# A change to a kernel

A Trainium2 kernel in raw Bass. Each change is traced through the code before it is run; then its result is given, and at the end why.

## The inputs

The reference program's inputs, by name, type and shape:

~~~text
L0_attn_x: float32 [16, 256, 256]
L0_attn_W_in: float32 [9248, 256]
L0_attn_conv_w: float32 [512, 1, 4]
L0_attn_conv_b: float32 [512]
L0_attn_A_log: float32 [32]
L0_attn_D_param: float32 [512]
L0_attn_dt_bias: float32 [32]
L0_attn_W_out: float32 [256, 512]
L0_ffn_gate_w: float32 [8, 256]
L0_ffn_w_up: float32 [704, 256]
L0_ffn_w_gate: float32 [704, 256]
L0_ffn_w_down: float32 [256, 704]
L0_ffn_up_A: float32 [8, 16, 256]
L0_ffn_up_B: float32 [8, 704, 16]
L0_ffn_gate_A: float32 [8, 16, 256]
L0_ffn_gate_B: float32 [8, 704, 16]
L0_ffn_down_A: float32 [8, 16, 704]
L0_ffn_down_B: float32 [8, 256, 16]
~~~

## The kernel

This version passes the check below. Parts that the changes do not touch are left out, as marked.

~~~python
import math
from contextlib import ExitStack
import concourse.bass as bass
from concourse import mybir
F32 = mybir.dt.float32
F32R = mybir.dt.float32r
ACT = mybir.ActivationFunctionType
ALU = mybir.AluOpType
AX_X = mybir.AxisListType.X
P = 128
SEQS, SEQ, DM = 16, 256, 256
TOK = SEQS * SEQ
TILES = TOK // P
KT = DM // P
H, HD, N = 32, 16, 128
DI = H * HD
CT = DI // P
TAPS = 4
GH = 4
GROUPS = H // GH
GCH = GH * HD
PH = 2
PCH = PH * HD
CPS = SEQ // P
BLK = 512
NBLK = TOK // BLK
TPB = BLK // P
E, R = 8, 16
HID = 704
HT = (HID + P - 1) // P
HP = HT * P
FULL = HID // P
LAST = HID - FULL * P
EPS = 1e-5
LORA_ALPHA = 2.0
NEG = -1.0e30
def f32(ap):
    return ap.bitcast(F32)
class Scope:
# ... lines 40 to 42 left out
    def sb(self, name, shape, dt=F32):
        return self.ctx.enter_context(self.nc.sbuf_tensor(f"{self.stage}_{name}", shape, dt))
    def bank(self, name):
        return self.ctx.enter_context(self.nc.psum_tensor(f"{self.stage}_{name}", [P, 512], F32))
    def sem(self, name):
        made = self.nc.alloc_semaphore(f"{self.stage}_{name}")
        self.over.append(made)
        return made
def three_passes(pe, out, wh, wl, xh, xl, start, stop, skip=False):
    pe.matmul(out, wh, xh, start=start, stop=False, skip_group_check=skip)
    pe.matmul(out, wh, xl, start=False, stop=False, skip_group_check=skip)
    return pe.matmul(out, wl, xh, start=False, stop=stop, skip_group_check=skip)
def at_least(eng, sem, value):
    if not isinstance(value, int) or value > 0:
        eng.wait_ge(sem, value)
def finish_moments(v, st, mean, rstd, stats_done, step, var_ready, root_done, rstd_done):
# ... lines 59 to 64 left out
    v.tensor_tensor(st[:, :, 0], st[:, :, 2], st[:, :, 5], ALU.add).then_inc(step, 1)
    v.wait_ge(step, 5)
    v.scalar_tensor_tensor(rstd[:], st[:, :, 0], 1.0 / DM, rstd[:], ALU.mult, ALU.add).then_inc(step, 1)
    v.wait_ge(step, 6)
    v.tensor_scalar(rstd[:], rstd[:], EPS, None, ALU.add).then_inc(var_ready, 1)
    v.wait_ge(root_done, 1)
    v.reciprocal(rstd[:], rstd[:]).then_inc(rstd_done, 1)
    v.wait_ge(rstd_done, 1)
def stage_heads(nc, d, keep):
# ... lines 74 to 79 stand in the diff
        VSTEP = 2 * PCH + HD
        LW = SEQ + P
        ncumT = sc.sb("cumT", [P, TILES, H])
# ... lines 83 to 85 left out
        w_h = [sc.sb(f"w_h{j}", [P, KT, 2 * N], F32R) for j in range(GH)]
        w_l = [sc.sb(f"w_l{j}", [P, KT, 2 * N], F32R) for j in range(GH)]
        bc = [sc.sb(f"bc{k}", [P, 2, 2, BLK], F32R) for k in range(2)]
        with ExitStack() as later:
            sl = Scope(nc, later, "hd")
            cum = [sl.sb("cum0", [P, GH, BLK])]
# ... lines 92 to 101 left out
        with ExitStack() as later:
# ... lines 103 to 106 left out
            wgate = Weights(sl, "gate", [
# ... lines 108 to 111 left out
        with ExitStack() as later:
# ... lines 113 to 116 left out
            yst = [sl.sb(f"yst{k}", [PCH, BLK]) for k in range(4)]
# ... lines 118 to 126 left out
        st = sc.sb("st", [P, TILES, 6])
        PAD = TAPS - 1
        vbuf = [sc.sb(f"vbuf{k}", [P, PAD + SEQ]) for k in range(2)]
        shift = sc.sb("shift", [P, TILES])
        taps = sc.sb("taps", [P, CT, TAPS])
        conv_b = sc.sb("conv_b", [P, CT])
        dt_bias = sc.sb("dt_bias", [2 * H, 1])
        a_log, na = sc.sb("a_log", [2 * H, 1]), sc.sb("na", [2 * H, 1])
        d_param = sc.sb("d_param", [PCH, GH // PH, GROUPS])
        ps_t = sc.bank("ps_t")
        ps_v = [[sc.bank(f"ps_v{k}{b}") for b in range(2)] for k in range(2)]
        ps_dt = sc.bank("ps_dt")
        ps_o = [sc.bank(f"ps_o{k}") for k in range(2)]
        ps_p = [ps_t, ps_v[0][0]]
        ps_c = [ps_v[0][1], ps_dt]
        ps_y = [ps_v[1][0], ps_v[1][1]]
        PB = 2
        x_in = [sc.sem(f"x_in{c}") for c in range(8)]
        stats_done, step, var_ready, root_done, rstd_done, norm_ready = (
            sc.sem(n) for n in ("stats_done", "step", "var_ready", "root_done", "rstd_done", "norm_ready"))
        small_in, pad_ready = sc.sem("small_in"), sc.sem("pad_ready")
        xn0_ready, xn1_ready, tr_done, xhi_done, xlo_done = (
            sc.sem(n) for n in ("xn0_ready", "xn1_ready", "tr_done", "xhi_done", "xlo_done"))
        v_done, acc_done, vbuf_done, dt_done, dt_evac, conv_step, pconv_step, silu_done = (
            sc.sem(n) for n in ("v_done", "acc_done", "vbuf_done", "dt_done", "dt_evac", "conv_step",
# ... lines 152 to 157 left out
        az_done, ex_done, ln_done, sp_done, ld_done, cum_done, cumtr_done, cumT_done = (
# ... lines 159 to 161 left out
        const_in, zeroed = sc.sem("const_in"), sc.sem("zeroed")
# ... lines 163 to 166 left out
        y_out = [sc.sem(f"y_out{k}") for k in range(4)]
# ... lines 168 to 170 left out
        p_done, bh_done, bl_done, c_done = (sc.sem(n) for n in ("p_done", "bh_done", "bl_done", "c_done"))
# ... lines 172 to 178 left out
        PARTS = (slice(0, CUT), slice(CUT, TILES))
        SLOTS = SEQS + 1
        MIDSLOT = 10
# ... lines 182 to 187 stand in the diff
        def chunk(c):
            return slice(c * W, (c + 1) * W)
        def place(t):
            i = t // GH
            return i, i // NBLK, i % NBLK, t % GH
# ... lines 193 to 197 left out
        def _(sp):
# ... lines 199 to 223 left out
            def load(i):
# ... lines 225 to 234 left out
                for s in range(2):
                    sp.dma_start(vst[k][:, CPS * s:CPS * (s + 1), :],
                                 d["val"][2 * q + s, :, :, g * GCH:(g + 1) * GCH]).then_inc(v_in[k], 16)
            def load_vT(i):
                g, q, k = i // NBLK, i % NBLK, i % 2
                at_least(sp, yhi_done, 2 * (i - 1))
# ... lines 241 to 252 stand in the diff
                             (a_log, "a_log")):
                sp.dma_start(dst[:], d[src]).then_inc(small_in, 16)
# ... lines 255 to 295 left out
        def _(pool):
# ... lines 297 to 325 left out
            def diag(k, part):
                row = GH * VSTEP
# ... lines 328 to 372 left out
        def _(pe):
# ... lines 374 to 455 left out
            def value(t, s, c, low):
                i, g, q, j = place(t)
                bank = ps_y[t // PH % 2]
# ... lines 459 to 502 left out
            def values(t):
# ... lines 504 to 506 left out
                for s in range(2):
                    for c in range(CPS):
# ... lines 509 to 514 stand in the diff
                if t == 0:
                    pe.wait_ge(cumT_done, CPS)
# ... lines 517 to 519 left out
                if t in (4, 10, 15):
                    c = (4, 10, 15).index(t) + 1
# ... lines 522 to 531 stand in the diff
                act.wait_ge(var_ready, part + 1)
                act.activation(rstd[:, PARTS[part]], rstd[:, PARTS[part]], ACT.Sqrt).then_inc(root_done, 1)
            def normalise(s):
                t = s * CPS
                act.wait_ge(norm_ready, 1 if t < CUT else 2)
                at_least(act, tr_done, s - 1)
                act.activation(xn[s % 2][:, 0, :], x_sb[:, t, :], ACT.Identity, bias=shift[:, t:t + 1],
                               scale=rstd[:, t:t + 1]).then_inc(xn0_ready, 1)
# ... lines 540 to 549 left out
            def step_sizes(n):
                act.wait_ge(dt_done, n + 1)
                rows = slice(H * (n % 2), H * (n % 2 + 1))
# ... lines 553 to 628 left out
            for t in range(UNITS + 1):
                if t < UNITS:
# ... lines 631 to 637 left out
                    act.activation(bc[t % 2][:, 0, 1, :], ps_p[(2 * t + 1) % PB][:], ACT.Copy).then_inc(bh_done, 1)
# ... lines 639 to 641 left out
                        exponential(0)
                    if t in (2, 3):
# ... lines 644 to 649 stand in the diff
                        act.wait_ge(mt_done, 2 * (t - 1) + s + 1)
                        act.activation(m_h[(t - 1) % 2][:, s, :], ps_c[s][:, 0:LW], ACT.Copy).then_inc(mh_done, 1)
# ... lines 652 to 656 left out
                if t == 7:
                    for c in range(2, CH):
                        decay_ln(c)
                if t in (8, 12):
                    decay_scale(t // 4)
# ... lines 662 to 668 stand in the diff
                for t in range(first, end):
                    if t % 4 == 0:
                        v.wait_ge(x_in[t // 4], 16)
                    v.bn_stats(st[:, t, :], x_sb[:, t, :]).then_inc(stats_done, 1)
# ... lines 673 to 777 left out
            for t in range(UNITS + 1):
                if t < UNITS:
                    i, g, q, j = place(t)
                    for b in range(2):
                        v.wait_ge(bh_done, 2 * t + b + 1)
                        v.tensor_tensor(bc[t % 2][:, 1, b, :], ps_p[(2 * t + b) % PB][:], f32(bc[t % 2][:, 0, b, :]),
                                        ALU.subtract).then_inc(bl_done, 1)
                    if t in (2, 3):
# ... lines 786 to 791 stand in the diff
                        v.wait_ge(c_done, 2 * (t - 1) + s + 1)
                        v.tensor_tensor(ps_c[s][:, 0:LW], ps_c[s][:, 0:LW], dec[(t - 1) % 3][:, s, :], ALU.mult
# ... lines 794 to 797 left out
                    for s in range(2):
                        v.wait_ge(mh_done, 2 * (t - 1) + s + 1)
                        v.tensor_tensor(m_l[(t - 1) % 2][:, s, :], ps_c[s][:, 0:LW], f32(m_h[(t - 1) % 2][:, s, :]),
                                        ALU.subtract).then_inc(ml_done, 1)
                if t in (0, 7, 11):
                    decay_softplus((0, 7, 11).index(t) + 1)
                if t in (2, 9, 13):
                    decay_scan((2, 9, 13).index(t) + 1)
                if t in (4, 11, 15):
                    decay_rows((4, 11, 15).index(t) + 1, ps_o[0][:, 0:SEQ])
# ... lines 808 to 814 stand in the diff
        self.raws = [sc.sb(f"{name}_{label}", list(hi.shape)) for label, hi, _, _ in items]
        self.loaded = [sc.sem(f"{name}_{label}_loaded") for label, _, _, _ in items]
        self.zeroed, self.hi_done, self.lo_done = (
            sc.sem(f"{name}_{n}") for n in ("zeroed", "hi_done", "lo_done"))
    def zero(self, pool):
        for raw in self.raws:
            pool.memset(raw[:], 0.0).then_inc(self.zeroed, 1)
# ... lines 822 to 826 left out
    def split_hi(self, act, first=0, end=None):
        for i, (_, hi, _, loads) in list(enumerate(self.items))[first:end]:
            act.wait_ge(self.loaded[i], 16 * len(loads))
            act.activation(hi[:], self.raws[i][:], ACT.Copy).then_inc(self.hi_done, 1)
    def split_lo(self, eng):
        for i, (_, hi, lo, _) in enumerate(self.items):
            eng.wait_ge(self.hi_done, i + 1)
            eng.tensor_tensor(lo[:], self.raws[i][:], f32(hi[:]), ALU.subtract).then_inc(self.lo_done, 1)
class StagedWeights:
    def __init__(self, sc, name, items, raws):
        self.items, self.raws = items, raws
        self.names = [label for label, _, _, _ in items]
        self.loaded = [sc.sem(f"{name}_{label}_loaded") for label in self.names]
        self.hi_done, self.lo_done = (sc.sem(f"{name}_{n}") for n in ("hi_done", "lo_done"))
# ... lines 841 to 844 left out
    def split_hi(self, act, label):
        i = self.names.index(label)
        _, hi, _, loads = self.items[i]
        act.wait_ge(self.loaded[i], 16 * len(loads))
        act.activation(hi, self.raws[label], ACT.Copy).then_inc(self.hi_done, 1)
    def split_lo(self, eng, label):
        i = self.names.index(label)
        _, hi, lo, _ = self.items[i]
        eng.wait_ge(self.hi_done, i + 1)
        eng.tensor_tensor(lo, self.raws[label], f32(hi), ALU.subtract).then_inc(self.lo_done, 1)
class Routing:
# ... lines 856 to 868 left out
        self.lg = tile(P, TILES, E)
# ... lines 870 to 879 left out
        self.small_in, self.step, self.top_done, self.hot_done, self.topT_done, self.hotT_done = (
            sc.sem(n) for n in ("small_in", "step", "top_done", "hot_done", "topT_done", "hotT_done"))
# ... lines 882 to 886 left out
    def find(self, v, p, r):
# ... lines 888 to 891 left out
        best, lg, cand, step = self.best_of[:, on], self.lg[:, on, :], self.cand[:, 0:tiles, :], self.step
# ... lines 893 to 910 left out
    def turn(self, pe, p, top_at, hot_at):
        pe.wait_ge(self.top_done, 2 * (p + 1))
        for c in range(CPS):
            last = pe.transpose(top_at[:, c * P:(c + 1) * P], self.top[p][:, c, :, :].rearrange("p r s -> p (r s)"),
                                self.ident)
        last.then_inc(self.topT_done, 1)
        pe.wait_ge(self.hot_done, 2 * (p + 1))
        for i, g in enumerate(self.groups(p)):
            last = pe.transpose(hot_at[:, i * P:(i + 1) * P],
                                self.hot[:, g * 8:(g + 1) * 8, :, :].rearrange("p t r e -> p (t r e)"), self.ident)
        last.then_inc(self.hotT_done, 1)
    def highest(self, v, p, top_at):
        v.wait_ge(self.topT_done, p + 1)
        v.tensor_reduce(self.mx[p], top_at, AX_X, ALU.max).then_inc(self.mx_step, 1)
        v.wait_ge(self.mx_step, p + 1)
        v.tensor_scalar(self.mx[p], self.mx[p], -1.0, None, ALU.mult).then_inc(self.mx_done, 1)
    def soften(self, act, p, top_at, hot_at):
        act.wait_ge(self.mx_done, p + 1)
        act.activation(self.soft[p], top_at, ACT.Exp, bias=self.mx[p], accum_out=self.tot[p]).then_inc(self.soft_exp, 1)
        act.wait_ge(self.hotT_done, p + 1)
# ... lines 931 to 951 left out
def stage_back(nc, d, keep, expert_items, routing):
    with ExitStack() as ctx:
        sc = Scope(nc, ctx, "bk")
        xh, xl, wg_h, wg_l = (keep[n] for n in ("xh", "xl", "wg_h", "wg_l"))
        msk0, wbc0 = keep["msk0"], keep["wbc0"]
        ident, rank, lg = routing.ident, routing.rank, routing.lg
# ... lines 958 to 960 left out
        raw_a, raw_b = sc.sb("raw_a", [P, 2048]), sc.sb("raw_b", [P, 1536])
        def two(tile, at, a, b):
# ... lines 963 to 972 left out
        gaps = (raw_b[:, HID:HP], raw_b[:, HP + FULL * P:HP + HID])
# ... lines 974 to 976 left out
        yb = [sc.sb(f"yb{k}", [P, CT, BLK]) for k in range(2)]
        sg = [sc.sb(f"sg{ct}", [P, BLK]) for ct in range(CT)]
        u_h = [sc.sb(f"u_h{k}", [P, CT, BLK], F32R) for k in range(2)]
        u_l = [sc.sb(f"u_l{k}", [P, CT, BLK], F32R) for k in range(2)]
        x_sb = [sc.sb(f"x{k}", [P, TPB, DM]) for k in range(2)]
        xn = sc.sb("xn", [P, TPB, DM])
# ... lines 983 to 994 stand in the diff
        g_done, sg_done, u_done, uh_done, ul_done, o_done, x_done, stats_done, moment_step = (
            sc.sem(n) for n in ("g_done", "sg_done", "u_done", "uh_done", "ul_done", "o_done", "x_done",
                                "stats_done", "moment_step"))
        var_ready, root_done, rstd_done, xn_ready, tr_done, hi_done, lo_done = (
            sc.sem(n) for n in ("var_ready", "root_done", "rstd_done", "xn_ready", "tr_done", "hi_done", "lo_done"))
        l_done, lT_done, lt_done, lg_done, zeroed, first_in = (
            sc.sem(n) for n in ("l_done", "lT_done", "lt_done", "lg_done", "zeroed", "first_in"))
        LASTSTEP = NBLK + 3
        block = ctx.enter_context(nc.Block())
        def live(n):
            return 0 <= n < NBLK
        def place(m):
# ... lines 1007 to 1029 stand in the diff
            sp.dma_start(ident, d["ident"]).then_inc(routing.small_in, 16)
# ... lines 1031 to 1037 stand in the diff
                    m = s - 2
                    sp.wait_ge(x_done, 2 * (m + 1))
                    sp.dma_start(d["x1"][:, m * TPB:(m + 1) * TPB, :], x_sb[m % 2][:]).then_inc(x1_out[m % 2], 16)
                    if live(s):
                        load_x(s)
                if s in LOADS:
                    labels, last, count = LOADS[s]
                    sp.wait_ge(last.lo_done, count)
# ... lines 1046 to 1055 left out
                if s == 8:
                    sp.wait_ge(routing.out, routing.stored(0))
                    for r in range(2):
                        sp.dma_start(msk0[:, r, :], d["hot"][r * E:(r + 1) * E, 0:BLK].unsqueeze(1)
                                     .broadcast_to([E, R, BLK])).then_inc(first_in, 16)
                    sp.dma_start(wbc0[:], d["soft"][:, 0:BLK].partition_broadcast(P)).then_inc(first_in, 16)
            sp.wait_ge(first_in, 48)
            for k in range(2):
                sp.wait_ge(x1_out[k], 16 * (NBLK // 2))
                sp.wait_ge(x2_out[k], 32 * ((NBLK - k) // 2))
        @block.tensor
        def _(pe):
# ... lines 1068 to 1074 stand in the diff
                                            kt == 0, kt == KT - 1)
                    last.then_inc(g_done, 1)
            def project_out(m):
# ... lines 1078 to 1083 stand in the diff
                    for q in (2 * b, 2 * b + 1):
                        tok = slice(q * P, (q + 1) * P)
                        for ct in range(CT):
                            last = three_passes(pe, ps_o[b][:, (q % 2) * DM:(q % 2 + 1) * DM],
# ... lines 1088 to 1090 left out
            def turn(m):
                if m == 0:
                    pe.wait_ge(routing.small_in, 32)
                pe.wait_ge(xn_ready, m + 1)
                at_least(pe, lo_done, m)
                for kt in range(KT):
                    for q in range(TPB):
                        last = pe.transpose(ps_t[kt][:, q * P:(q + 1) * P], xn[:, q, kt * P:(kt + 1) * P], ident)
                last.then_inc(tr_done, 1)
            def logits(m):
# ... lines 1101 to 1108 left out
                last.then_inc(l_done, 1)
            def turn_logits(m):
                pe.wait_ge(lT_done, m + 1)
                at_least(pe, lg_done, m)
                if m == 3:
                    pe.wait_ge(routing.soft_exp, 1)
                    pe.wait_ge(routing.hot_copied, 1)
                for q in range(TPB):
# ... lines 1117 to 1154 stand in the diff
                        act.wait_ge(u_done, CT * s + ct + 1)
                        act.activation(u_h[s % 2][:, ct, :], yb[s % 2][:, ct, :], ACT.Copy).then_inc(uh_done, 1)
                if s == 1:
# ... lines 1158 to 1163 stand in the diff
                if live(s - 2):
                    m = s - 2
# ... lines 1166 to 1171 left out
                    last.then_inc(hi_done, 1)
                if s >= NBLK:
                    for label in SPLITS.get(s, ()):
                        expert_w.split_hi(act, label)
        @block.gpsimd
        def _(pool):
            for part in (raw_b[:, 0:KT * P], *gaps):
                pool.memset(part, 0.0).then_inc(zeroed, 1)
# ... lines 1180 to 1187 stand in the diff
                    expert_w.split_lo(pool, label)
        @block.vector
        def _(v):
            def low(s, ct):
                v.wait_ge(uh_done, CT * s + ct + 1)
# ... lines 1193 to 1204 left out
            def residual(m):
                k = m % 2
                v.wait_ge(x_in[k], 16 * (m // 2 + 1))
                for b in range(2):
                    v.wait_ge(o_done, 2 * m + b + 1)
                    two = x_sb[k][:, 2 * b:2 * b + 2, :]
                    v.tensor_tensor(two, ps_o[b][:].rearrange("p (q d) -> p q d", q=2), two, ALU.add).then_inc(x_done, 1)
# ... lines 1212 to 1240 stand in the diff
                if live(s - 2):
                    normalise(s - 2)
# ... lines 1243 to 1249 left out
                if live(s - 1):
                    residual(s - 1)
# ... lines 1252 to 1260 stand in the diff
EXPERT_WEIGHTS = (("bu", [HP], 1, 0), ("bg", [HP], 1, 768), ("au", [KT, P], 0, 0), ("ag", [KT, P], 0, 256),
                  ("wu", [KT, HP], 0, 512), ("wg", [KT, FULL * P], 1, 1536), ("da", [HT, P], 1, 2816),
                  ("wd", [HT, DM], 0, 2048), ("db", [DM], 1, 3584))
def expert_weights(xh, xl, d):
    w = {}
    for name, shape, half, at in EXPERT_WEIGHTS:
        for part, place in (("h", xh), ("l", xl)):
# ... lines 1268 to 1288 left out
def stage_experts(nc, d, w, keep, routing):
    with ExitStack() as ctx:
        sc = Scope(nc, ctx, "ffn")
# ... lines 1292 to 1295 left out
        x2h = [keep["x2h0"], sc.sb("x2h1", [P, KT, BLK], F32R)]
        x2l = [keep["x2l0"], sc.sb("x2l1", [P, KT, BLK], F32R)]
# ... lines 1298 to 1308 left out
        mix_h, mix_l = (sc.sb(n, [P, HT, BLK], F32R) for n in ("mix_h", "mix_l"))
        z_f = [keep["late"][:, r * BLK:(r + 1) * BLK] for r in range(2)]
        z_h, z_l = sc.sb("z_h", [P, BLK], F32R), sc.sb("z_l", [P, BLK], F32R)
        ps_u = [sc.bank(f"ps_u{j}") for j in range(2)]
        ps_g = [sc.bank(f"ps_g{j}") for j in range(2)]
        ps_d = [sc.bank(f"ps_d{r}") for r in range(2)]
        ps_a = [sc.bank(f"ps_a{b}") for b in range(2)]
        top_at = ps_d[0][0:4 * (NBLK - routing.PARTS[1][0]), 0:SEQ]
        hot_at = ps_d[1][:, 0:len(routing.groups(1)) * P]
        x2_in, msk_in, w_in, x1_in, out_done = (
            [sc.sem(f"{n}{k}") for k in range(2)] for n in ("x2_in", "msk_in", "w_in", "x1_in", "out_done"))
        ax_done, mdif_done, amf_done, amh_done, aml_done = (
            sc.sem(n) for n in ("ax_done", "mdif_done", "amf_done", "amh_done", "aml_done"))
        ug0_done, ug1_done, s0_done, s1_done, p0_done, p1_done = (
            sc.sem(n) for n in ("ug0_done", "ug1_done", "s0_done", "s1_done", "p0_done", "p1_done"))
        chf_done, chh_done, chl_done, mixf_done, mixh_done, mixl_done, da_done = (
            sc.sem(n) for n in ("chf_done", "chh_done", "chl_done", "mixf_done", "mixh_done", "mixl_done",
                                "da_done"))
        zp_done, zf_done, zh_done, zl_done, fin_done, fin_evac = (
# ... lines 1328 to 1334 left out
        def gate_of(h):
            h %= HT
            return ps_g[h % 2][LAST:2 * LAST, :] if h == FULL else ps_g[h % 2][:]
        def up_of(h):
            h %= HT
# ... lines 1340 to 1350 stand in the diff
                for h in range(HT):
                    step(n, h, k)
# ... lines 1353 to 1359 left out
        def live(n, end):
            return not isinstance(n, int) or 0 <= n < end
# ... lines 1362 to 1403 left out
        def _(pe):
            def a_x(n, k):
                at_least(pe, x2_in[k], 16 * (n + k))
                for b, (w_h, w_l) in enumerate(((au_h, au_l), (ag_h, ag_l))):
                    at_least(pe, fin_evac, 2 * (n - 2) + b + 1)
                    at_least(pe, amf_done, 4 * n)
                    for kt in range(KT):
# ... lines 1411 to 1427 stand in the diff
                if h == 5 and live(n + 1, NBLK):
                    a_x(n + 1, 1 - k)
                hid = slice(h * P, (h + 1) * P)
                if live(c, STEPS):
# ... lines 1432 to 1441 left out
                    for out, w_h, w_l, b_h, b_l, a, read in () if h == FULL else (
# ... lines 1443 to 1445 left out
                        for kt in range(KT):
                            three_passes(pe, out[:], w_h[:, kt, hid], w_l[:, kt, hid],
                                         x2h[k][:, kt, :], x2l[k][:, kt, :], kt == 0, False)
                        pe.wait_ge(aml_done, 4 * n + a + 1)
# ... lines 1450 to 1459 stand in the diff
                    prev = slice(hh * P, (hh + 1) * P)
                    pe.wait_ge(p0_done, c)
# ... lines 1462 to 1561 left out
        def _(v):
# ... lines 1563 to 1574 left out
            def step(n, h, k):
# ... lines 1576 to 1606 left out
                if h == 4 and live(n - 1, NBLK):
                    m, kk = n - 1, 1 - k
                    v.wait_ge(x1_in[kk], 8 * (m - kk) + 16)
                    for b in range(2):
                        v.wait_ge(fin_done, 2 * m + b + 1)
                        two = xo[kk][:, 2 * b:2 * b + 2, :]
# ... lines 1613 to 1635 left out
def program(nc, d):
    before = len(Scope.over)
    with ExitStack() as whole:
        sm = Scope(nc, whole, "m")
        keep = {"xh": sm.sb("xh", [P, KT, TOK], F32R), "xl": sm.sb("xl", [P, KT, TOK], F32R)}
        for n in ("wg_h", "wg_l"):
            keep[n] = sm.sb(n, [P, KT, DI], F32R)
        with ExitStack() as ctx:
            sc = Scope(nc, ctx, "k")
            keep.update(mean=sc.sb("mean", [P, TILES]), rstd=sc.sb("rstd", [P, TILES]))
            stage_heads(nc, d, keep)
        nc.clear_and_free_semaphores(Scope.over[before:])
        nc.all_engine_barrier()
        keep.update(x2h0=sm.sb("x2h0", [P, KT, BLK], F32R), x2l0=sm.sb("x2l0", [P, KT, BLK], F32R),
                    msk0=sm.sb("msk0", [P, 2, BLK]), wbc0=sm.sb("wbc0", [P, 2, BLK]), late=sm.sb("late", [P, 4 * BLK]))
# ... lines 1651 to 1654 left out
def kernel(**inputs):
# ... lines 1656 to 1688 left out
    }
    nc = bacc.Bacc("TRN2", target_bir_lowering=False, num_devices=1)
# ... lines 1691 to 1697 stand in the diff
    d["out"] = nc.dram_tensor("out", [SEQS, SEQ, DM], F32, kind="ExternalOutput").ap()
    program(nc, d)
    r = run_bass_kernel_spmd(nc, [arrays], core_ids=[0])
    return r.results[0]["out"]
~~~

## The check

Each version is built for the chip and then run in the instruction-level simulator with its race detector on. The run must end, and the outputs must be finite and agree with the reference within bounds. A version can fail by a data race, a semaphore race, a deadlock, NaN or inf, wrong values, a read of memory that it has not written, or a refusal by the build. The simulator fills memory that was never written with NaN and refuses most reads of bytes that still belong to an earlier tile.

## Change 1, to the kernel above

~~~diff
--- before.py
+++ after.py
@@ -74,6 +74,7 @@
     with ExitStack() as ctx:
         sc = Scope(nc, ctx, "hd")
         mean, rstd, xh, xl = (keep[n] for n in ("mean", "rstd", "xh", "xl"))
+        wg_h, wg_l = keep["wg_h"], keep["wg_l"]
         CH = 4
         RING = 6
         W = TOK // 2 // CH
@@ -182,6 +183,7 @@
         ITERS = GROUPS * NBLK
         UNITS = GH * ITERS
         HALVES = UNITS // PH
+        SPLIT_GATE = (UNITS - 15, UNITS - 13)
         block = ctx.enter_context(nc.Block())
         def live(n):
             return 0 <= n < SEQS
@@ -241,12 +243,12 @@
                 sp.dma_start(vT[k][:], d["vT"][g * GCH:(g + 1) * GCH, q * BLK:(q + 1) * BLK]
                              .rearrange("(a c) l -> c a l", c=PCH)).then_inc(vT_in[k], 16)
             def store(i):
-                first = i // NBLK * SEQS + 2 * (i % NBLK)
+                g, q = i // NBLK, i % NBLK
                 for a in range(GH // PH):
                     h = 2 * i + a
                     sp.wait_ge(y_evac, h + 1)
-                    sp.dma_start(d["y"][first:first + 2, a * PCH:(a + 1) * PCH, :].rearrange("s c l -> c s l"),
-                                 yst[h % 4][:].rearrange("c (s l) -> c s l", s=2)).then_inc(y_out[h % 4], 16)
+                    row = g % 2 * GCH + a * PCH
+                    sp.dma_start(d["y"][q, row:row + PCH, g // 2, :], yst[h % 4][:]).then_inc(y_out[h % 4], 16)
             for c in range(2):
                 load_x(c)
             for dst, src in ((ident, "ident"), (taps, "taps"), (conv_b, "conv_b"), (dt_bias, "dt_bias"),
@@ -509,6 +511,16 @@
                         value(t, s, c, False)
                         last = value(t, s, c, True)
                 last.then_inc(pv_done, 1)
+            def first_gate(ct):
+                if ct == 0:
+                    pe.wait_ge(wgate.lo_done, KT)
+                    pe.wait_ge(cumT_done, CPS * CH)
+                if ct == 2:
+                    pe.wait_ge(bl_done, 2 * UNITS)
+                bank = (ps_o[0], ps_o[1], ps_p[0], ps_p[1])[ct]
+                for kt in range(KT):
+                    three_passes(pe, bank[:], wg_h[:, kt, ct * P:(ct + 1) * P], wg_l[:, kt, ct * P:(ct + 1) * P],
+                                 xh[:, kt, 0:BLK], xl[:, kt, 0:BLK], kt == 0, kt == KT - 1)
             for t in range(UNITS + 3):
                 if t < UNITS:
                     project(t)
@@ -522,10 +534,17 @@
                     pe.wait_ge(vtok_c0, SEQS)
                     pe.wait_ge(cumT_done, CPS * c)
                     transpose_cum(c, ps_o[0])
+                if t == UNITS:
+                    first_gate(0)
                 if 1 <= t <= UNITS:
                     scores_and_values(t - 1, t - 3 if t >= 3 else None)
+                if t == UNITS:
+                    first_gate(1)
                 if t > UNITS:
                     values(t - 3)
+                if t == UNITS + 1:
+                    first_gate(2)
+            first_gate(3)
         @block.scalar
         def _(act):
             def root(part):
@@ -644,6 +663,10 @@
                         copy_rows(SEQS - 4 + t)
                     if g + 1 < GROUPS and to_split(q, j) is not None:
                         split_weights(g + 1, to_split(q, j))
+                    if t in SPLIT_GATE:
+                        kt = SPLIT_GATE.index(t)
+                        act.wait_ge(wgate.loaded[0], 16)
+                        act.activation(wg_h[:, kt, :], wgate.raws[0][:, kt, :], ACT.Copy).then_inc(wgate.hi_done, 1)
                 if t >= 1:
                     at_least(act, pv_done, t - 2)
                     for s in range(2):
@@ -662,7 +685,6 @@
                 if t % PH == 0 and t >= 4:
                     copy_low(t // PH - 2)
             copy_low(HALVES - 1)
-            wgate.split_hi(act)
         @block.vector
         def _(v):
             def moments(first, end):
@@ -786,6 +808,11 @@
                         copy_rows(SEQS - 4 + t)
                     if g + 1 < GROUPS and to_split(q, j) is not None:
                         split_weights(g + 1, to_split(q, j))
+                    if t in SPLIT_GATE:
+                        kt = SPLIT_GATE.index(t)
+                        v.wait_ge(wgate.hi_done, kt + 1)
+                        v.tensor_tensor(wg_l[:, kt, :], wgate.raws[0][:, kt, :], f32(wg_h[:, kt, :]), ALU.subtract
+                                        ).then_inc(wgate.lo_done, 1)
                 if t >= 1:
                     v.wait_ge(exp_done, t)
                     for s in range(2):
@@ -808,7 +835,6 @@
                 if t in (3, 5):
                     decay_abs((t + 1) // 2)
             evacuate(HALVES - 1)
-            wgate.split_lo(v)
 class Weights:
     def __init__(self, sc, name, items):
         self.items = items
@@ -983,12 +1009,14 @@
         x2h = [keep["x2h0"]] + [sc.sb(f"x2h{k}", [P, KT, BLK], F32R) for k in range(2)]
         x2l = [keep["x2l0"]] + [sc.sb(f"x2l{k}", [P, KT, BLK], F32R) for k in range(2)]
         lgT = sc.sb("lgT", [P, BLK])
+        idle = sc.sb("idle", [P, 1])
         st = [sc.sb(f"st{k}", [P, TPB, 6]) for k in range(2)]
         mean, rstd = ([sc.sb(f"{n}{k}", [P, TPB]) for k in range(2)] for n in ("mean", "rstd"))
-        ps_g = [sc.bank(f"ps_g{k}") for k in range(2)]
         ps_o = [sc.bank(f"ps_o{b}") for b in range(2)]
         ps_t = [sc.bank(f"ps_t{kt}") for kt in range(KT)]
         ps_l, ps_lt = sc.bank("ps_l"), sc.bank("ps_lt")
+        ps_g = [sc.bank(f"ps_g{k}") for k in range(2)]
+        first_gate = [ps_g[0], ps_g[1], ps_o[0], ps_o[1]]
         top_at = ps_lt[0:4 * routing.PARTS[0][1], 0:SEQ]
         hot_at = ps_lt[:, SEQ:SEQ + P]
         y_in, x_in, x1_out, x2_out = ([sc.sem(f"{n}{k}") for k in range(2)] for n in ("y_in", "x_in", "x1_out", "x2_out"))
@@ -1007,23 +1035,19 @@
             return 0 if m == 0 else 1 + (m - 1) % 2
         @block.sync
         def _(sp):
-            y_view = d["y"].rearrange("(c f s) r l -> f r c s l", c=CT, f=2)
             x_view = d["x"].rearrange("s (c p) d -> p (s c) d", p=P)
-            def load_y(n):
-                k = n % 2
+            def load_y(n, half):
                 at_least(sp, ul_done, CT * (n - 1))
-                for half in range(2):
-                    rows = slice(half * GCH, (half + 1) * GCH)
-                    for ct in range(CT):
-                        sp.dma_start(yb[k][rows, ct, :].rearrange("p (s l) -> p s l", l=SEQ),
-                                     y_view[half, :, ct, n * 2:n * 2 + 2, :]).then_inc(y_in[k], 16)
+                two = slice(2 * half, 2 * half + 2)
+                sp.dma_start(yb[n % 2][:, two, :], d["y"][n, :, two, :]).then_inc(y_in[n % 2], 16)
             def load_x(n):
                 k = n % 2
                 at_least(sp, xn_ready, n - 1)
                 at_least(sp, x1_out[k], 16 * (n // 2))
                 sp.dma_start(x_sb[k][:], x_view[:, n * TPB:(n + 1) * TPB, :]).then_inc(x_in[k], 16)
-            load_y(0)
+            load_y(0, 0)
             out_w.load(sp, "out")
+            load_y(0, 1)
             load_x(0)
             sp.wait_ge(zeroed, 3)
             route_w.load(sp, "route")
@@ -1031,7 +1055,8 @@
             sp.dma_start(rank, d["rank"]).then_inc(routing.small_in, 16)
             for s in range(LASTSTEP):
                 if live(s + 1):
-                    load_y(s + 1)
+                    for half in range(2):
+                        load_y(s + 1, half)
                 if s == 0:
                     load_x(1)
                 if live(s - 2):
@@ -1068,7 +1093,7 @@
             def gate(n):
                 cols = slice(n * BLK, (n + 1) * BLK)
                 for ct in range(CT):
-                    at_least(pe, sg_done, CT * n + ct - 1)
+                    pe.wait_ge(sg_done, ct + 1 if n == 1 and ct < 2 else CT * n + ct - 1)
                     for kt in range(KT):
                         last = three_passes(pe, ps_g[ct % 2][:], wg_h[:, kt, ct * P:(ct + 1) * P],
                                             wg_l[:, kt, ct * P:(ct + 1) * P], xh[:, kt, cols], xl[:, kt, cols],
@@ -1078,6 +1103,7 @@
                 k = m % 2
                 if m == 0:
                     pe.wait_ge(out_w.lo_done, 1)
+                    pe.wait_ge(sg_done, CT)
                 pe.wait_ge(ul_done, CT * (m + 1))
                 for b in range(2):
                     at_least(pe, x_done, 2 * (m - 1) + b + 1)
@@ -1117,38 +1143,36 @@
                     last = pe.transpose(ps_lt[:, q * P:(q + 1) * P], lgT[:, q * P:(q + 1) * P], ident)
                 last.then_inc(lt_done, 1)
             for s in range(LASTSTEP):
-                if live(s):
+                if 0 < s < NBLK:
                     gate(s)
                 if s == 6:
                     pe.wait_ge(lg_done, 3)
                     routing.turn(pe, 0, top_at, hot_at)
-                if s < NBLK and live(s - 3):
+                if s >= NBLK and live(s - 3):
                     logits(s - 3)
                 if live(s - 1):
                     project_out(s - 1)
-                if s >= NBLK:
+                if s < NBLK and live(s - 3):
                     logits(s - 3)
+                if s < NBLK and live(s - 2):
+                    turn(s - 2)
                 if live(s - 3):
                     turn_logits(s - 3)
-                if live(s - 2):
+                if s >= NBLK and live(s - 2):
                     turn(s - 2)
         @block.scalar
         def _(act):
             for s in range(LASTSTEP):
                 if live(s):
                     for ct in range(CT):
-                        act.wait_ge(g_done, CT * s + ct + 1)
+                        at_least(act, g_done, CT * (s - 1) + ct + 1)
                         at_least(act, u_done, CT * (s - 1) + ct + 1)
-                        act.activation(sg[ct][:], ps_g[ct % 2][:], ACT.Silu).then_inc(sg_done, 1)
+                        act.activation(sg[ct][:], (ps_g[ct % 2] if s else first_gate[ct])[:], ACT.Silu).then_inc(sg_done, 1)
                 if s == 0:
                     out_w.split_hi(act, "out")
                 if live(s - 2):
                     act.wait_ge(var_ready, s - 1)
                     act.activation(rstd[s % 2][:], rstd[s % 2][:], ACT.Sqrt).then_inc(root_done, 1)
-                if live(s - 3):
-                    act.wait_ge(l_done, s - 2)
-                    at_least(act, lt_done, s - 3)
-                    act.activation(lgT[:], ps_l[:], ACT.Copy).then_inc(lT_done, 1)
                 if live(s):
                     at_least(act, o_done, 2 * (s - 1))
                     for ct in range(CT):
@@ -1158,6 +1182,12 @@
                     route_w.split_hi(act, "route")
                 if s == 6:
                     routing.soften(act, 0, top_at, hot_at)
+                if live(s - 3):
+                    act.wait_ge(l_done, s - 2)
+                    at_least(act, lt_done, s - 3)
+                    act.activation(lgT[:], ps_l[:], ACT.Copy).then_inc(lT_done, 1)
+                if live(s - 2) and live(s + 1):
+                    act.activation(idle[:], idle[:], ACT.Silu)
                 if s < NBLK:
                     for label in SPLITS.get(s, ()):
                         expert_w.split_hi(act, label)
@@ -1180,8 +1210,8 @@
             for s in range(LASTSTEP):
                 if live(s):
                     k = s % 2
-                    pool.wait_ge(y_in[k], 128 * (s // 2 + 1))
                     for ct in range(CT):
+                        pool.wait_ge(y_in[k], 32 * (s // 2) + 16 * (ct // 2 + 1))
                         pool.wait_ge(sg_done, CT * s + ct + 1)
                         pool.tensor_tensor(yb[k][:, ct, :], yb[k][:, ct, :], sg[ct][:], ALU.mult).then_inc(u_done, 1)
                 for label in SPLITS.get(s, ()):
@@ -1212,29 +1242,35 @@
                     for q in range(2 * b, 2 * b + 2):
                         v.wait_ge(x_done, 2 * m + b + 1)
                         v.bn_stats(st[k][:, q, :], x_sb[k][:, q, :]).then_inc(stats_done, 1)
+            def moments(m):
+                k = m % 2
+                sums, dif, var = st[k][:, :, 0], st[k][:, :, 3], rstd[k][:]
                 v.wait_ge(stats_done, TPB * (m + 1))
-                v.tensor_tensor(mean[k][:], st[k][:, :, 1], st[k][:, :, 4], ALU.add).then_inc(moment_step, 1)
-                v.tensor_tensor(rstd[k][:], st[k][:, :, 1], st[k][:, :, 4], ALU.subtract).then_inc(moment_step, 1)
-                v.wait_ge(moment_step, 6 * m + 2)
-                v.tensor_scalar(mean[k][:], mean[k][:], 0.5, None, ALU.mult).then_inc(moment_step, 1)
-                v.scalar_tensor_tensor(rstd[k][:], rstd[k][:], 0.25, rstd[k][:], ALU.mult, ALU.mult
+                v.tensor_tensor(sums, st[k][:, :, 1], st[k][:, :, 4], ALU.add).then_inc(moment_step, 1)
+                v.tensor_tensor(dif, st[k][:, :, 1], st[k][:, :, 4], ALU.subtract).then_inc(moment_step, 1)
+                v.scalar_tensor_tensor(var, st[k][:, :, 2], EPS * DM, st[k][:, :, 5], ALU.add, ALU.add
                                        ).then_inc(moment_step, 1)
-                v.tensor_tensor(st[k][:, :, 0], st[k][:, :, 2], st[k][:, :, 5], ALU.add).then_inc(moment_step, 1)
-                v.wait_ge(moment_step, 6 * m + 5)
-                v.scalar_tensor_tensor(rstd[k][:], st[k][:, :, 0], 1.0 / DM, rstd[k][:], ALU.mult, ALU.add
-                                       ).then_inc(moment_step, 1)
-                v.wait_ge(moment_step, 6 * m + 6)
-                v.tensor_scalar(rstd[k][:], rstd[k][:], EPS, None, ALU.add).then_inc(var_ready, 1)
+                v.wait_ge(moment_step, 5 * m + 2)
+                v.scalar_tensor_tensor(dif, dif, 0.25, dif, ALU.mult, ALU.mult).then_inc(moment_step, 1)
+                v.tensor_scalar(mean[k][:], sums, 0.5, None, ALU.mult).then_inc(moment_step, 1)
+                v.wait_ge(moment_step, 5 * m + 5)
+                v.scalar_tensor_tensor(var, var, 1.0 / DM, dif, ALU.mult, ALU.add).then_inc(var_ready, 1)
+            def split_low(m):
+                v.wait_ge(hi_done, m + 1)
+                for kt in range(KT):
+                    last = v.tensor_tensor(x2l[place(m)][:, kt, :], ps_t[kt][:], f32(x2h[place(m)][:, kt, :]), ALU.subtract)
+                last.then_inc(lo_done, 1)
+            def copy_logits(m):
+                v.wait_ge(lt_done, m + 1)
+                v.tensor_copy(lg[:, m * TPB:(m + 1) * TPB, :],
+                              ps_lt[:].rearrange("p (q e) -> p q e", q=TPB)[:, :, 0:E]).then_inc(lg_done, 1)
             for s in range(LASTSTEP):
                 if s == 0:
                     out_w.split_lo(v, "out")
                 if live(s - 3):
-                    m = s - 3
-                    v.wait_ge(hi_done, m + 1)
-                    for kt in range(KT):
-                        last = v.tensor_tensor(x2l[place(m)][:, kt, :], ps_t[kt][:], f32(x2h[place(m)][:, kt, :]),
-                                               ALU.subtract)
-                    last.then_inc(lo_done, 1)
+                    split_low(s - 3)
+                if live(s - 2):
+                    moments(s - 2)
                 if live(s):
                     low(s, 0)
                     low(s, 1)
@@ -1252,9 +1288,7 @@
                 if s == 6:
                     routing.share(v, 0)
                 if live(s - 3):
-                    v.wait_ge(lt_done, s - 2)
-                    v.tensor_copy(lg[:, (s - 3) * TPB:(s - 2) * TPB, :],
-                                  ps_lt[:].rearrange("p (q e) -> p q e", q=TPB)[:, :, 0:E]).then_inc(lg_done, 1)
+                    copy_logits(s - 3)
                 if s in (4, 5):
                     v.wait_ge(lg_done, 2)
                     routing.find(v, 0, s - 4)
@@ -1340,11 +1374,12 @@
             return ps_g[h % 2][0:LAST, :] if h == FULL else ps_u[h % 2][:]
         def low_of(hi, lo, h):
             return (hi, slice(LAST, 2 * LAST)) if h % HT == FULL else (lo, slice(0, P))
-        def down_passes(pe, out, hi, lo, w_h, w_l, h, start, stop, swap):
+        def down_passes(pe, out, hi, lo, w_h, w_l, h, start, stop, swap, skip=False):
             terms = [(hi, w_h), (hi, w_l)] if h == FULL else [(hi, w_h), (lo, w_h), (hi, w_l)]
             for m, (x, w) in enumerate(terms):
                 a, b = (x, w) if swap else (w, x)
-                last = pe.matmul(out, a, b, start=start and m == 0, stop=stop and m == len(terms) - 1)
+                last = pe.matmul(out, a, b, start=start and m == 0, stop=stop and m == len(terms) - 1,
+                                 skip_group_check=skip)
             return last
         def walk(eng, step):
             def blocks(n, k):
@@ -1411,17 +1446,23 @@
                         last = three_passes(pe, ps_a[b][:], w_h[:, kt, :], w_l[:, kt, :],
                                             x2h[k][:, kt, :], x2l[k][:, kt, :], kt == 0, kt == KT - 1)
                     last.then_inc(ax_done, 1)
-            def output(n, k):
-                pe.wait_ge(mixl_done, HT * (n + 1))
+            def output(n, hidden):
+                for h in hidden:
+                    if h == 0:
+                        pe.wait_ge(amf_done, 4 * NBLK if isinstance(n, int) and n == NBLK - 1 else 4 * (n + 2))
+                        at_least(pe, fin_evac, 2 * n)
+                    pe.wait_ge(mixl_done, HT * n + h + 1)
+                    for q in range(TPB):
+                        tok = slice(q * P, (q + 1) * P)
+                        down_passes(pe, ps_a[q // 2][:, (q % 2) * DM:(q % 2 + 1) * DM], mix_h[:, h, tok], mix_l[:, h, tok],
+                                    wd_h[:, h, :], wd_l[:, h, :], h, h == 0 and q % 2 == 0, False, True, True)
+            def output_last(n):
                 pe.wait_ge(zl_done, n + 1)
                 for b in range(2):
                     for q in (2 * b, 2 * b + 1):
                         tok = slice(q * P, (q + 1) * P)
-                        out = ps_a[b][:, (q % 2) * DM:(q % 2 + 1) * DM]
-                        for h in range(HT):
-                            down_passes(pe, out, mix_h[:, h, tok], mix_l[:, h, tok],
-                                        wd_h[:, h, :], wd_l[:, h, :], h, h == 0, False, True)
-                        last = three_passes(pe, out, z_h[:, tok], z_l[:, tok], db_h[:], db_l[:], False, True)
+                        last = three_passes(pe, ps_a[b][:, (q % 2) * DM:(q % 2 + 1) * DM], z_h[:, tok], z_l[:, tok],
+                                            db_h[:], db_l[:], False, q % 2 == 1, True)
                     last.then_inc(fin_done, 1)
             def step(n, h, k):
                 c = n * HT + h
@@ -1450,10 +1491,10 @@
                         last = three_passes(pe, out[:], b_h[:, hid], b_l[:, hid],
                                             am_h[k][:, a, :], am_l[k][:, a, :], False, True)
                     last.then_inc(ug0_done, 1)
-                if h == 4 and live(n - 1, NBLK):
-                    if live(n, NBLK):
-                        pe.wait_ge(amf_done, 4 * (n + 1))
-                    output(n - 1, 1 - k)
+                if live(n - 1, NBLK):
+                    output(n - 1, {1: (0, 1), 2: (2, 3), 3: (4,), 4: (5,)}.get(h, ()))
+                    if h == 4:
+                        output_last(n - 1)
                 if live(c - 1, STEPS):
                     hh = (h - 1) % HT
                     nn, kk = (n, k) if h >= 1 else (n - 1, 1 - k)
@@ -1691,7 +1732,7 @@
     d = {n: nc.dram_tensor(n, v.shape, mybir.dt.from_np(v.dtype), kind="ExternalInput").ap()
          for n, v in arrays.items()}
     for n, shape, dt in (("vT", [DI, TOK], F32), ("val", [SEQS, P, CPS, DI], F32),
-                         ("cum", [H, TOK], F32), ("y", [GROUPS * SEQS, GCH, SEQ], F32), ("x1", [P, TILES, DM], F32),
+                         ("cum", [H, TOK], F32), ("y", [NBLK, P, CT, BLK], F32), ("x1", [P, TILES, DM], F32),
                          ("x2h", [NBLK, P, KT, BLK], F32), ("x2l", [NBLK, P, KT, BLK], F32),
                          ("hot", [2 * E, TOK], F32), ("soft", [2, TOK], F32)):
         d[n] = nc.dram_tensor(f"{n}_scratch", shape, dt, kind="Internal").ap()
~~~

### Trace

1. Hunks in order.
   - heads: `wg_h, wg_l` are bound; `SPLIT_GATE` is added; `store` uses a new layout of DRAM `y`.
   - heads PE: `first_gate(ct)` writes `ps_o[0]`, `ps_o[1]`, `ps_p[0]`, `ps_p[1]`.
   - heads ACT and Vector: the gate split moves into the unit loop, per `kt`, on `wgate.hi_done` and `wgate.lo_done`.
   - back allocations: `idle` is new; `ps_g` is now allocated last; a `first_gate` list of banks appears.
   - back sync: `load_y(n, half)` is two DMAs per block on `y_in[n % 2]`.
   - back PE: gate waits change, block 0's gate is dropped, and logits/turn are reordered.
   - back ACT: `g_done` counts change, the `lgT` copy moves, an idle Silu is added.
   - back Pool: `y_in` wait per half.
   - back Vector: `moments` is rewritten; `split_low` and `copy_logits` become functions.
   - experts: the output accumulation is spread over steps h = 1 to 4. Program: the shape of `y`.

2. Layout of `y`. Channel is g*64 + a*32 + c, with DI = 512. `row = g % 2 * GCH + a * PCH` with column tile `g // 2` gives g=5, a=1: row 96, tile 2, so 2*128+96 = 352 = 5*64+32. The token order inside block q is the 512 columns of `yst`. The load `d["y"][n, :, two, :]` into `yb[:, two, :]` has the same shape [128, 2, 512]. This agrees.

3. Gate split. UNITS = 4*8*8 = 256, so the trips are t = 241 and 243. ACT increments `hi_done` to 1 then 2, Vector waits `kt + 1`, and `lo_done` reaches 2 = KT before `first_gate(0)`. The loads of `wgate` stand in lines left out, so their timing cannot be followed. Nothing printed fails here.

4. Are the heads banks free when `first_gate` writes them? `ps_o[0]` was last read by `decay_rows`; `pe.wait_ge(cumT_done, CPS * CH)` asks for 8, the total of four chunks of two. `ps_p[0]` and `ps_p[1]` are last read by Vector's low split; `pe.wait_ge(bl_done, 2 * UNITS)` asks for 512, reached at t = 255. Of PE's work, Vector's splits at t = 255 need nothing later than projection 255, issued earlier on PE, so no cycle appears.

5. Does the back stage read the same physical banks? Heads order is ps_t 0, ps_v 1 to 4, ps_dt 5, ps_o 6 and 7. Back order is ps_o 0 and 1, ps_t 2 and 3, ps_l 4, ps_lt 5, ps_g 6 and 7. So ct 0, 1 go 6, 7 and ct 2, 3 go 0, 1, matching `[ps_g[0], ps_g[1], ps_o[0], ps_o[1]]`. The barrier between stages orders the accesses. The data was however written under the heads' tensor names, so an ownership-tracking simulator could object. The bytes themselves are the intended ones and were written.

6. Back gate counts. Block 0 adds nothing to `g_done`; ACT at s=1, ct=0 waits 1, and at s=7, ct=3 waits 28, equal to 7*4. PE gate(1): ct 0 waits `sg_done` 1, ct 1 waits 2, ct 2 waits 4+2-1 = 5, which means ACT has read `ps_g[0]` for ct 0 of block 1. `project_out(0)` waits `sg_done` 4 before overwriting `ps_o`. These close.

7. `y_in`. Before, all eight DMAs of a block were awaited together: `128 * (s // 2 + 1)`. Now each block has two DMAs of 16 on one semaphore, and Pool waits `32 * (s // 2) + 16 * (ct // 2 + 1)`. For s=0: ct 0 and 1 wait 16, ct 2 and 3 wait 32. Sync issues `load_y(0, 0)`, the `out_w` load, then `load_y(0, 1)`. For block 1 onward the loop `for half in range(2): load_y(s + 1, half)` issues them back to back; the only wait inside is `at_least(sp, ul_done, CT * (n - 1))`, the same value for both halves and satisfied once.

8. Can the wait of 16 be met by the wrong DMA? Both halves of block 1 are in flight together on `y_in[1]`, and Pool at s=1, ct=0 waits 16. The Trainium skill's DMA page says a DMA's semaphore is raised by engines that finish independently, and that two DMAs in flight sharing one semaphore let a wait pass before the earlier one has fully landed. Eight increments from half 0 and eight from half 1 give 16 with half of the first missing. Being issued from the same queue does not order the completions, by the same page. Does anything else tie half 0 to Pool's read? `sg_done` comes from ACT and says nothing of `yb`. So the intermediate wait is ambiguous on every block, s=0 to 7; the multiply of `yb[k][:, 0, :]` could read unlanded bytes as well. The per-slot scheme shown elsewhere (`x_in[c]`, `y_out[h % 4]`) has no such partial wait in printed lines.

9. `idle`. `act.activation(idle[:], idle[:], ACT.Silu)` runs for s = 2 to 6. No line of the diff writes it first, and as a new name no unchanged line can. The memsets cover `raw_b[:, 0:KT * P]` and `gaps` only. Its result feeds nothing, but at s=2 it reads bytes that this tensor never wrote: NaN if untouched, or an earlier stage's leftovers. This is a second fault, met after step 8's wait.

10. `moments`. Per block five `moment_step` increments: sums, dif, var, dif squared, mean. The wait 5m+2 covers sums and dif; 5m+5 covers the rest. var = (M2a+M2b+EPS*DM)/DM + dif²/4, the same quantity as before. Slots 0 and 3 of `st` serve as scratch and are rewritten by the next `bn_stats` of that parity. This closes.

11. Order of logits and turn. For s=3: PE runs project_out(2), logits(0), turn(1), turn_logits(0); ACT copies `lgT` after `l_done` 1, before the `hi` split waiting on turn(1). Vector runs `split_low(0)` first, so `lo_done` 1 satisfies both. At s=6 `soften` precedes the `lgT` copy, and PE's routing turn precedes logits. No cycle.

12. Experts. `ps_a[b]` holds two outputs; only q even at h=0 starts, clearing the bank's bits, and q odd then overwrites where bits are clear, as the PSUM page describes; `skip_group_check` is passed. `output(n)` first waits `amf_done` 4*(n+2), capped at 32 for the last, and `fin_evac` 2n. The next `a_x` at h=5 follows `output_last` and waits `fin_evac`. Vector's mix timing is left out.

13. Weighing. The `y_in` half wait is ambiguous from the first back step on every schedule, ahead of the `idle` read at s=2. Reads of banks under new names in step 5 and the unwritten `idle` leave some chance of a memory-read failure instead. The forecast is a semaphore race on `y_in`.

Verdict before the run: it fails with a semaphore race (chance of passing: 12 in 100).

### Result

The version read memory that it had not written, or went out of bounds.

~~~text
RuntimeError: Attempt to read data for psum tensor bk_ps_g0 (id: 15) accessed memory that's potentially conflicting with
  - hd_ps_o0 (line 46, 
~~~

## Trying a fix

Step 5 found it: `bk_ps_g0` (id 15) reads the bank that `first_gate(0)` wrote as `hd_ps_o0`; the message is cut after line 46. Four banks need one owner through all stages. The shared `y_in` count of step 8 and unwritten `idle` of step 9 are mended too.

~~~diff
--- before.py
+++ after.py
@@ -135,8 +135,9 @@
         a_log, na = sc.sb("a_log", [2 * H, 1]), sc.sb("na", [2 * H, 1])
         d_param = sc.sb("d_param", [PCH, GH // PH, GROUPS])
-        ps_t = sc.bank("ps_t")
-        ps_v = [[sc.bank(f"ps_v{k}{b}") for b in range(2)] for k in range(2)]
+        gate_banks = keep["gate_banks"]
+        ps_t = gate_banks[2]
+        ps_v = [[gate_banks[3], sc.bank("ps_v01")], [sc.bank(f"ps_v1{b}") for b in range(2)]]
         ps_dt = sc.bank("ps_dt")
-        ps_o = [sc.bank(f"ps_o{k}") for k in range(2)]
+        ps_o = gate_banks[0:2]
         ps_p = [ps_t, ps_v[0][0]]
         ps_c = [ps_v[0][1], ps_dt]
@@ -1011,10 +1012,12 @@
         lgT = sc.sb("lgT", [P, BLK])
         idle = sc.sb("idle", [P, 1])
+        idle_done = sc.sem("idle_done")
+        y_late = [sc.sem(f"y_late{k}") for k in range(2)]
         st = [sc.sb(f"st{k}", [P, TPB, 6]) for k in range(2)]
         mean, rstd = ([sc.sb(f"{n}{k}", [P, TPB]) for k in range(2)] for n in ("mean", "rstd"))
-        ps_o = [sc.bank(f"ps_o{b}") for b in range(2)]
+        ps_o = keep["gate_banks"][2:4]
         ps_t = [sc.bank(f"ps_t{kt}") for kt in range(KT)]
         ps_l, ps_lt = sc.bank("ps_l"), sc.bank("ps_lt")
-        ps_g = [sc.bank(f"ps_g{k}") for k in range(2)]
+        ps_g = keep["gate_banks"][0:2]
         first_gate = [ps_g[0], ps_g[1], ps_o[0], ps_o[1]]
         top_at = ps_lt[0:4 * routing.PARTS[0][1], 0:SEQ]
@@ -1040,5 +1043,5 @@
                 at_least(sp, ul_done, CT * (n - 1))
                 two = slice(2 * half, 2 * half + 2)
-                sp.dma_start(yb[n % 2][:, two, :], d["y"][n, :, two, :]).then_inc(y_in[n % 2], 16)
+                sp.dma_start(yb[n % 2][:, two, :], d["y"][n, :, two, :]).then_inc((y_in, y_late)[half][n % 2], 16)
             def load_x(n):
                 k = n % 2
@@ -1188,5 +1191,6 @@
                     act.activation(lgT[:], ps_l[:], ACT.Copy).then_inc(lT_done, 1)
                 if live(s - 2) and live(s + 1):
-                    act.activation(idle[:], idle[:], ACT.Silu)
+                    act.wait_ge(idle_done, s - 1)
+                    act.activation(idle[:], idle[:], ACT.Silu).then_inc(idle_done, 1)
                 if s < NBLK:
                     for label in SPLITS.get(s, ()):
@@ -1206,4 +1210,5 @@
         @block.gpsimd
         def _(pool):
+            pool.memset(idle[:], 0.0).then_inc(idle_done, 1)
             for part in (raw_b[:, 0:KT * P], *gaps):
                 pool.memset(part, 0.0).then_inc(zeroed, 1)
@@ -1212,5 +1217,5 @@
                     k = s % 2
                     for ct in range(CT):
-                        pool.wait_ge(y_in[k], 32 * (s // 2) + 16 * (ct // 2 + 1))
+                        pool.wait_ge((y_in, y_late)[ct // 2][k], 16 * (s // 2 + 1))
                         pool.wait_ge(sg_done, CT * s + ct + 1)
                         pool.tensor_tensor(yb[k][:, ct, :], yb[k][:, ct, :], sg[ct][:], ALU.mult).then_inc(u_done, 1)
@@ -1344,6 +1349,5 @@
         z_f = [keep["late"][:, r * BLK:(r + 1) * BLK] for r in range(2)]
         z_h, z_l = sc.sb("z_h", [P, BLK], F32R), sc.sb("z_l", [P, BLK], F32R)
-        ps_u = [sc.bank(f"ps_u{j}") for j in range(2)]
-        ps_g = [sc.bank(f"ps_g{j}") for j in range(2)]
+        ps_u, ps_g = keep["gate_banks"][0:2], keep["gate_banks"][2:4]
         ps_d = [sc.bank(f"ps_d{r}") for r in range(2)]
         ps_a = [sc.bank(f"ps_a{b}") for b in range(2)]
@@ -1682,4 +1686,5 @@
         for n in ("wg_h", "wg_l"):
             keep[n] = sm.sb(n, [P, KT, DI], F32R)
+        keep["gate_banks"] = [sm.bank(f"gate_bank{b}") for b in range(4)]
         with ExitStack() as ctx:
             sc = Scope(nc, ctx, "k")
~~~

Writer and reader now use one tensor per bank, and every stage still takes eight: four kept, four its own. Each `y` half counts to 16 per visit on its own semaphore, and `idle` is zeroed before its first read, each later read waiting for the last write. Three semaphores are added. The risk is a left-out line that relies on the old bank names or order, or a further fault in the experts' new output order. Chance of passing: 68 in 100.

The patched version failed with a data race.

~~~text
PsumBankConflict: PSUM bank conflict (core 0): DVE READ(bk_ps_lt) and the earlier PE WRITE(bk_ps_lt) both use PSUM bank 7, partitions 0-31, and nothing orders them: the earlier instruction is PE instruction #9353 and engine DVE is only synchronized with PE instructions through #9352. Two engines may not access one 2048-byte PSUM bank within the same 32-partition quadrant at the same time, reads included and whether or not their bytes overlap (here partitions 0-127 on PE and 0-7 on DVE): the bank is one single-ported RAM per partition and the hardware does not arbitrate. On trn2 the NEFF runs to completion and NRT reports TRAINIUM_NC_ERROR_TYPE_PSUM_COLLISION (NRT_EXEC_COMPLETED_WITH_ERR, code 1004), a colliding read can return corrupted data and a colliding Activation or DVE write is mostly dropped; measured for every pairing of a PE write, an Activation read or write and a DVE read or write in one block, clean across quadrants and across banks. Order the two with a semaphore wait, or put them on different banks. (neuron-cc's scheduler fences such pairs, in a pass concourse does not 
~~~

### A second try, on top of the first

The first try's faults are gone; one they hid shows. The message, cut at its end, names `bk_ps_lt`, last of eight, so bank 7. DVE on partitions 0-7 fits `highest` reading `top_at`; PE #9352 is then the last top transpose, which raises `topT_done`, and #9353 the first hot one, into `hot_at` of that bank. Before the change, ACT at s=6 awaited `l_done` 4 ahead of its `uh_done` copies, and PE issued `logits(3)` behind `routing.turn`, so Vector's `low` likely ordered the hot transposes ahead of `highest`. The change moved the `lgT` copy behind those copies. `highest` must itself await `hotT_done` 1 for part 0. Part 1 uses `ps_d[0]` and `ps_d[1]`, two banks, and needs no such wait.

~~~diff
--- before.py
+++ after.py
@@ -949,4 +949,6 @@
     def highest(self, v, p, top_at):
         v.wait_ge(self.topT_done, p + 1)
+        if p == 0:
+            v.wait_ge(self.hotT_done, 1)
         v.tensor_reduce(self.mx[p], top_at, AX_X, ALU.max).then_inc(self.mx_step, 1)
         v.wait_ge(self.mx_step, p + 1)
~~~

PE raises `hotT_done` after the last hot transpose, so the reduction, and through `mx_done` also ACT's `Exp` read, follow every write of `turn` to the bank. PE needs only `lg_done` 3 and the find counts, likely complete in Vector's step 5, so no cycle should arise; the old order imposed the same wait indirectly. `turn_logits(3)` still awaits `soft_exp` and `hot_copied`. What remains is an unseen fault in left-out lines or in the experts' spread output. Chance of passing: 70 in 100.

The patched version passed the check.

The run confirms the two patches together, in the simulator and not on a chip. The added wait is all that differs from the run before; the hunks of the first patch were not tested one by one. The wait cures the collision by holding `highest` back until the hot transposes have ended. The placement of `highest` and the find counts were guessed from left-out lines. "PE needs only `lg_done` 3 and the find counts" omits `gate(6)`, whose waits reach `sg_done` 26. "one owner through all stages" overstates: the handoff spans heads and back.

## Why change 1 failed

The rule that decides the first fault is the check's own: most reads of bytes that still belong to an earlier tile are refused. Before the change the back stage's `gate(0)` wrote `ps_g` itself before ACT read it, so no result crossed the stages in a bank.

That refusal comes from the checker, and nothing shown says that the chip would have read other values. The Trainium skill's PSUM page says that data stays in the physical bank across kernels, and `nc.all_engine_barrier()` stands between the stages.

The second fault falls under another rule of that page: two engines may not access one bank and 32-partition quadrant at once, even at disjoint columns. `top_at` and `hot_at` are disjoint columns of `ps_lt`, and `topT_done` covers only the first set of transposes. A chip could meet this one whenever the two accesses overlap in time: by that page a colliding read mostly returns wrong data. No run on a chip is shown.

The trace in hindsight. Step 5 stood on the first fault: it noted that "an ownership-tracking simulator could object", then weighed it lightly because "The bytes themselves are the intended ones".

Step 13 put the `y_in` wait first. Yet ACT's refused read at s = 0 waits for nothing in its block, while Pool's first `y_in` wait needs a DMA to land, so the run met that read first.

Step 11 went through the new order of logits and turn and asked only whether it makes a cycle. It did not ask which orderings the old sequence had supplied, and, as far as the printed lines show, the collision that the second run reported came from one of those.

No run reported the other two findings, and none tested them alone. Step 8's shared count is a real hazard by the skill's DMA page, and step 9's unwritten `idle` is sound too. The patched version gives the second half its own `y_late`, and has `idle_done` cover the memset and every later read of `idle`.

To carry over. When a change has one stage leave a PSUM result for a later stage, check that both use one tensor that stays allocated across the handoff; matching bank positions do not satisfy a checker that tracks which tensor owns the bytes. When a change reorders an engine's work, look for lost orderings as well as cycles: a wait that moves may have kept two engines apart in a bank that it does not name.
